# A change to a kernel

A Trainium2 kernel in raw Bass. Each change is traced through the code before it is run; then its result is given, and at the end why.

## The inputs

The reference program's inputs, by name, type and shape:

~~~text
x: float32 [2, 256, 64, 64]
L0_conv_w_qkv: float32 [768, 256]
L0_conv_w_proj: float32 [256, 256]
L1_conv_g_w: float32 [256, 256]
L1_conv_g_b: float32 [256]
L1_conv_theta_w: float32 [64, 64]
L1_conv_theta_b: float32 [64]
L1_conv_phi_w: float32 [64, 192]
L1_conv_phi_b: float32 [64]
L1_conv_W_w: float32 [256, 256]
L1_conv_W_b: float32 [256]
L1_conv_bn_gamma: float32 [256]
L1_conv_bn_beta: float32 [256]
L1_conv_bn_mean: float32 [256]
L1_conv_bn_var: float32 [256]
~~~

## The kernel

This version passes the check below. Parts that the changes do not touch are left out, as marked.

~~~python
from contextlib import ExitStack
import concourse.bass as bass
from concourse import mybir
ALU = mybir.AluOpType
ACT = mybir.ActivationFunctionType
AX = mybir.AxisListType
F32 = mybir.dt.float32
F16 = mybir.dt.float16
B, C, H, W = 2, 256, 64, 64
N = H * W
CT = C // 128
HEADS, D = 8, 32
G = 4
NG = HEADS // G
CH = 512
NC = N // CH
JT = N // 128
CM = C // 4
M = N // 4
MT = M // 128
EPS = 1e-5
QS = 16.0
MW = 1024.0
SCORE = 1.0 / (QS * QS * float(D) ** 0.5)
RING = 4
SIZES = [3, 3, 2, 3, 3, 2] * 8
NOPS = len(SIZES)
UNITS = JT * G
STARTS = [sum(SIZES[:o]) for o in range(NOPS)]
SUM_PE = [5, 12, 19, 29, 30, 31]
SUM_V = [j for j in range(JT) if j not in SUM_PE]
def adds_through(j):
    return max(1, sum(1 for t in SUM_V if t <= j) - 1)
ADDS = adds_through(JT - 1)
DONE_BY = [next(o for o in range(NOPS) if STARTS[o] + SIZES[o] >= G * (j + 1)) for j in range(JT)]
assert sum(SIZES) == UNITS and SUM_V[:2] == [0, 1]
def conv_seq(nc, x, wqkv, wproj, gw, gb, tw, tb, pw, pb, ww, wb, bn_g, bn_b, bn_m, bn_v, out, o_dram, l_dram, r_dram):
    x_v = x.rearrange("b (t p) n -> b p t n", p=128)
    out_v = out.rearrange("b (t p) n -> b p t n", p=128)
    o_v = o_dram.rearrange("b (t p) n -> b p t n", p=128)
    with ExitStack() as root:
        used = {}
        def unique(name):
            used[name] = used.get(name, 0) + 1
            return name if used[name] == 1 else f"{name}_{used[name]}"
        def sb(ctx, name, shape, dt=F32):
            return ctx.enter_context(nc.sbuf_tensor(unique(name), shape, dt))
        def sem(ctx, name):
            return ctx.enter_context(nc.semaphore(unique(name)))
        bank = [root.enter_context(nc.psum_tensor(f"bank{i}", [128, 1536], F32)) for i in range(2)]
        psOL = root.enter_context(nc.psum_tensor("psOL", [128, 2 * CH], F32))
        psO, psL = psOL[:, 0:CH], psOL[:, CH:2 * CH]
        def slot(i):
            return bank[i % 6 // 3][:, (i % 3) * CH:(i % 3 + 1) * CH]
        wq_sb = sb(root, "wq_sb", [128, CT, 3 * C])
# ... lines 56 to 61 left out
        tb_sb = sb(root, "tb_sb", [CM, 2])
        sA = sb(root, "sA", [128, CT, 3])
        epsc = sb(root, "epsc", [128, 1])
        ident = sb(root, "ident", [128, 128])
        ones = sb(root, "ones", [128, 128])
        X = sb(root, "X", [128, CT, N])
        def end_phase(ctx, sems):
            with nc.Block() as block:
                @block.gpsimd
                def _(pool):
                    for s in sems:
                        pool.sem_clear(s)
        with ExitStack() as ctx:
            s_w = sem(ctx, "s_w")
            s_zero = sem(ctx, "s_zero")
            s_id = sem(ctx, "s_id")
            s_sq = sem(ctx, "s_sq")
            s_bn = sem(ctx, "s_bn")
            loads = [(wq_sb[:], wqkv.rearrange("(t p) o -> p t o", p=128)),
                     (wp_sb[:], wproj.rearrange("(t p) o -> p t o", p=128)),
                     (gw_sb[:], gw.rearrange("(t p) o -> p t o", p=128)),
                     (ww_sb[:], ww.rearrange("(t p) o -> p t o", p=128))]
            small = [(tw_sb[0:CM, :], tw), (pw_sb[CM:128, 0, :], pw[0:128 - CM, :]),
                     (pw_sb[:, 1, :], pw[128 - CM:, :]),
                     (tb_sb[:, 0:1], tb.rearrange("(p a) -> p a", a=1)),
# ... lines 87 to 90 left out
            with nc.Block() as block:
                @block.sync
                def _(sp):
                    for dst, src in loads:
                        sp.dma_start(dst, src).then_inc(s_w, 16)
                    sp.wait_ge(s_zero, 2)
                    for dst, src in small:
                        sp.dma_start(dst, src).then_inc(s_w, 16)
                    sp.wait_ge(s_w, 16 * (len(loads) + len(small)))
                @block.gpsimd
                def _(pool):
                    nc.gpsimd.memset(ident[:], 0.0).then_inc(s_id, 1)
                    pool.wait_ge(s_id, 1)
                    nc.gpsimd.affine_select(out=ident[:], in_=ident[:], compare_op=ALU.not_equal, fill=1.0,
                                            base=0, pattern=[[-1, 128]], channel_multiplier=1).then_inc(s_id, 1)
                    pool.wait_ge(s_id, 2)
                @block.vector
                def _(dve):
                    nc.vector.memset(tw_sb[:], 0.0).then_inc(s_zero, 1)
                    nc.vector.memset(pw_sb[:, 0, :], 0.0).then_inc(s_zero, 1)
                    nc.vector.memset(ones[:], 1.0)
                    dve.wait_ge(s_w, 16 * (len(loads) + len(small)))
                    nc.vector.tensor_scalar(sA[:, :, 0], col[:, :, 5], EPS, None, ALU.add).then_inc(s_bn, 1)
                    dve.wait_ge(s_bn, 1)
                    nc.vector.reciprocal(sA[:, :, 1], sA[:, :, 0]).then_inc(s_bn, 1)
                    dve.wait_ge(s_sq, 1)
                    nc.vector.tensor_tensor(sA[:, :, 1], sA[:, :, 0], col[:, :, 2], ALU.mult).then_inc(s_bn, 1)
                    nc.vector.tensor_tensor(col[:, :, 6], col[:, :, 1], col[:, :, 4], ALU.subtract).then_inc(s_bn, 1)
                    dve.wait_ge(s_bn, 4)
                    nc.vector.tensor_tensor(col[:, :, 7], col[:, :, 6], sA[:, :, 1], ALU.mult).then_inc(s_bn, 1)
                    dve.wait_ge(s_bn, 5)
                    nc.vector.tensor_tensor(sA[:, :, 2], col[:, :, 7], col[:, :, 3], ALU.add).then_inc(s_bn, 1)
                    dve.wait_ge(s_bn, 6)
                @block.scalar
                def _(act):
                    act.wait_ge(s_bn, 2)
                    nc.scalar.activation(sA[:, :, 0], sA[:, :, 1], ACT.Sqrt).then_inc(s_sq, 1)
            end_phase(ctx, [s_w, s_zero, s_id, s_sq, s_bn])
        def layer0(b):
            with ExitStack() as ctx:
                Qst = sb(ctx, "Qst", [128, G, N], F16)
                Kst = sb(ctx, "Kst", [128, G, N], F16)
                V = sb(ctx, "V", [128, JT, C])
                s_x = sem(ctx, "s_x")
                s_pad = sem(ctx, "s_pad")
                s_mm = sem(ctx, "s_mm")
                s_ev = sem(ctx, "s_ev")
                s_hi = sem(ctx, "s_hi")
                with nc.Block() as block:
                    @block.sync
                    def _(sp):
                        for t in range(CT):
                            sp.dma_start(X[:, t, :], x_v[b, :, t, :]).then_inc(s_x, 16)
                    @block.gpsimd
                    def _(pool):
                        nc.gpsimd.memset(Qst[96:128, :, :], 0.0)
                        nc.gpsimd.memset(Kst[96:128, :, :], 0.0).then_inc(s_pad, 1)
                        pool.wait_ge(s_pad, 1)
                        nc.gpsimd.memset(Kst[96:97, :, :], MW).then_inc(s_pad, 1)
                        pool.wait_ge(s_pad, 2)
                    @block.tensor
                    def _(pe):
                        pe.wait_ge(s_x, 16 * CT)
                        for j in range(JT):
                            if j >= 6:
                                pe.wait_ge(s_ev, j - 5)
                            for t in range(CT):
                                last = nc.tensor.matmul(slot(j)[:, 0:C], X[:, t, j * 128:(j + 1) * 128],
                                                        wq_sb[:, t, 2 * C:3 * C], start=(t == 0), stop=(t == CT - 1))
                            last.then_inc(s_mm, 1)
                    @block.vector
                    def _(dve):
                        for j in range(JT):
                            dve.wait_ge(s_mm, j + 1)
                            nc.vector.tensor_copy(V[:, j, :], slot(j)[:, 0:C]).then_inc(s_ev, 1)
                        dve.wait_ge(s_ev, JT)
                end_phase(ctx, [s_x, s_pad, s_mm, s_ev])
                for g in range(NG):
                    with ExitStack() as c2:
                        hi = [sb(c2, f"hi{k}", [128, N], F16) for k in range(2)]
                        lo = [sb(c2, f"lo{k}", [128, N], F16) for k in range(2)]
                        s_st = sem(c2, "s_st")
                        with nc.Block() as block:
                            @block.tensor
                            def _(pe):
                                for u in range(2 * NC):
                                    k, c = divmod(u, NC)
                                    if u >= 6:
                                        pe.wait_ge(s_ev, u - 5)
                                    for t in range(CT):
                                        w = wq_sb[:, t, k * C + g * 128:k * C + (g + 1) * 128]
                                        last = nc.tensor.matmul(slot(u), w, X[:, t, c * CH:(c + 1) * CH],
                                                                start=(t == 0), stop=(t == CT - 1))
                                    last.then_inc(s_mm, 1)
                            @block.scalar
                            def _(act):
                                for u in range(2 * NC):
                                    k, c = divmod(u, NC)
                                    act.wait_ge(s_mm, u + 1)
                                    nc.scalar.activation(hi[k][:, c * CH:(c + 1) * CH], slot(u), ACT.Copy,
                                                         scale=QS).then_inc(s_hi, 1)
                            @block.vector
                            def _(dve):
                                for u in range(2 * NC):
                                    k, c = divmod(u, NC)
                                    dve.wait_ge(s_hi, u + 1)
                                    nc.vector.scalar_tensor_tensor(
                                        out=lo[k][:, c * CH:(c + 1) * CH], in0=slot(u), scalar=QS,
                                        in1=hi[k][:, c * CH:(c + 1) * CH],
                                        op0=ALU.mult, op1=ALU.subtract).then_inc(s_ev, 1)
                            @block.sync
                            def _(sp):
                                n = 0
                                for k, dst, parts in ((0, Qst, (hi[0], lo[0], hi[0])), (1, Kst, (hi[1], hi[1], lo[1]))):
                                    sp.wait_ge(s_ev, NC * (k + 1))
                                    for h in range(G):
                                        for r, part in enumerate(parts):
                                            sp.dma_start(dst[r * D:(r + 1) * D, h, :],
                                                         part[h * D:(h + 1) * D, :]).then_inc(s_st, 16)
                                            n += 16
                                sp.wait_ge(s_st, n)
                        end_phase(c2, [s_mm, s_ev, s_hi, s_st])
                    with ExitStack() as c2:
                        mp = sb(c2, "mp", [128, G, JT, 3])
                        mcol = sb(c2, "mcol", [128, G * JT])
                        mrow = sb(c2, "mrow", [128, 128], F16)
                        s_s = sem(c2, "s_s")
                        s_m = sem(c2, "s_m")
                        s_t = sem(c2, "s_t")
                        s_r = sem(c2, "s_r")
                        parts = [(0, 3), (3, 6), (6, 8)]
                        n_it = G * len(parts)
                        with nc.Block() as block:
                            @block.tensor
                            def _(pe):
                                with pe.Fori(0, JT) as it:
                                    for h in range(G):
                                        for k, (c0, c1) in enumerate(parts):
                                            o = h * 3 + k
                                            pe.wait_ge(s_m, it * n_it + o + 1)
                                            for c in range(c0, c1):
                                                last = nc.tensor.matmul(
                                                    bank[o % 2][:, (c - c0) * CH:(c - c0 + 1) * CH],
                                                    Qst[0:96, h, bass.ds(it * 128, 128)],
                                                    Kst[0:96, h, c * CH:(c + 1) * CH], start=True, stop=True)
                                            last.then_inc(s_s, 1)
                                pe.wait_ge(s_t, 1)
                                nc.tensor.transpose(psL[:, 0:128], mcol[:, :], ident[:, :]).then_inc(s_s, 1)
                            @block.vector
                            def _(dve):
                                dve.sem_inc(s_m, 2)
                                with dve.Fori(0, JT) as it:
                                    for h in range(G):
                                        for k, (c0, c1) in enumerate(parts):
                                            o = h * 3 + k
                                            dve.wait_ge(s_s, it * n_it + o + 1)
                                            nc.vector.tensor_reduce(
                                                mp[:, h, bass.ds(it, 1), k], bank[o % 2][:, 0:(c1 - c0) * CH],
                                                AX.X, ALU.max).then_inc(s_m, 1)
                                dve.wait_ge(s_m, 2 + JT * n_it)
                                nc.vector.tensor_reduce(mcol[:, :], mp[:].rearrange("p h i k -> p (h i) k"),
                                                        AX.X, ALU.max).then_inc(s_t, 1)
                                dve.wait_ge(s_s, JT * n_it + 1)
                                nc.vector.tensor_scalar(mrow[:, :], psL[:, 0:128], -1.0 / MW, None,
                                                        ALU.mult).then_inc(s_t, 1)
                            @block.sync
                            def _(sp):
                                sp.wait_ge(s_t, 2)
                                for h in range(G):
                                    sp.dma_start(Qst[96:97, h, :], mrow[h * JT:(h + 1) * JT, :]).then_inc(s_r, 16)
                                sp.wait_ge(s_r, 16 * G)
                        end_phase(c2, [s_s, s_m, s_t, s_r])
                    with ExitStack() as c2:
                        P = sb(c2, "P", [128, RING * G, CH])
                        acc = sb(c2, "acc", [128, G, CH])
                        OL = sb(c2, "OL", [128, 2 * CH])
# ... lines 267 to 274 left out
                        with nc.Block() as block:
                            @block.tensor
                            def _(pe):
                                def scores(before, o, c):
                                    if before is not None:
                                        pe.wait_ge(s_exp, before)
                                    for k in range(SIZES[o]):
                                        j, h = divmod(STARTS[o] + k, G)
                                        last = nc.tensor.matmul(bank[o % 2][:, k * CH:(k + 1) * CH],
                                                                Kst[:, h, j * 128:(j + 1) * 128],
                                                                Qst[:, h, bass.ds(c * CH, CH)], start=True, stop=True)
                                    last.then_inc(s_ready, 1)
                                def sums(src, first, last):
                                    for h in range(G):
                                        mm = nc.tensor.matmul(psL[h * D:(h + 1) * D, :], ones[:, 0:D], src(h),
                                                              start=first, stop=last)
                                    return mm
                                def values(c, j):
                                    pe.wait_ge(s_exp, c * NOPS + DONE_BY[j] + 1)
                                    if j == 0:
                                        pe.wait_ge(s_free, c + 1)
                                    for h in range(G):
                                        last = nc.tensor.matmul(psO[h * D:(h + 1) * D, :],
                                                                V[:, j, g * 128 + h * D:g * 128 + (h + 1) * D],
                                                                P[:, (j % RING) * G + h, :],
                                                                start=(j == 0), stop=(j == JT - 1))
                                    if j in SUM_PE:
                                        last = sums(lambda h: P[:, (j % RING) * G + h, :], j == SUM_PE[0], j == JT - 1)
                                    last.then_inc(s_pv, 1)
                                    if j == JT - 2:
                                        pe.wait_ge(s_add, (c + 2) * ADDS)
                                        sums(lambda h: acc[:, h, :], False, False).then_inc(s_accr, 1)
                                def chunk(c, go_on):
                                    nxt = 0
                                    for o in range(NOPS):
                                        if o + 2 < NOPS:
                                            scores(c * NOPS + o + 1, o + 2, c)
                                        elif go_on:
                                            scores(c * NOPS + o + 1, o + 2 - NOPS, c + 1)
                                        while nxt < JT and DONE_BY[nxt] <= o:
                                            values(c, nxt)
                                            nxt += 1
                                for o in range(2):
                                    scores(None, o, 0)
                                with pe.Fori(0, NC - 1) as c:
                                    chunk(c, True)
                                chunk(NC - 1, False)
                            @block.scalar
                            def _(act):
                                with act.Fori(0, NC) as c:
                                    for o in range(NOPS):
                                        act.wait_ge(s_ready, c * NOPS + o + 1)
                                        u0 = STARTS[o]
                                        j0, j1 = u0 // G, (u0 + SIZES[o] - 1) // G
                                        if j0 != j1 or u0 % G == 0:
                                            act.wait_ge(s_pv, c * JT + j1 + 1)
                                            if j1 >= RING:
                                                act.wait_ge(s_add, (c + 1) * ADDS + adds_through(j1 - RING))
                                            else:
                                                act.wait_ge(s_add, c * ADDS + adds_through(j1 - RING + JT))
                                        r = u0 % (RING * G)
                                        s3 = bank[o % 2][:, 0:SIZES[o] * CH].rearrange("p (u n) -> p u n", n=CH)
                                        nc.scalar.activation(P[:, r:r + SIZES[o], :], s3, ACT.Exp,
                                                             scale=SCORE).then_inc(s_exp, 1)
                            @block.vector
                            def _(dve):
                                dve.sem_inc(s_pv, RING)
                                dve.sem_inc(s_add, ADDS)
                                dve.sem_inc(s_accr, 1)
                                dve.sem_inc(s_free, 1)
                                dve.sem_inc(s_out, 32)
                                with dve.Fori(0, NC) as c:
                                    for n, j in enumerate(SUM_V[1:]):
                                        dve.wait_ge(s_exp, c * NOPS + DONE_BY[j] + 1)
                                        new = P[:, (j % RING) * G:(j % RING + 1) * G, :]
                                        if n == 0:
                                            dve.wait_ge(s_accr, c + 1)
                                            old = P[:, 0:G, :]
                                        else:
                                            dve.wait_ge(s_add, (c + 1) * ADDS + n)
                                            old = acc[:]
                                        nc.vector.tensor_tensor(acc[:], old, new, ALU.add).then_inc(s_add, 1)
                                    dve.wait_ge(s_pv, RING + (c + 1) * JT)
                                    dve.wait_ge(s_out, 32 * (c + 1))
                                    nc.vector.tensor_copy(OL[:], psOL[:]).then_inc(s_free, 1)
                            @block.sync
                            def _(sp):
                                with sp.Fori(0, NC) as c:
                                    sp.wait_ge(s_free, c + 2)
                                    sp.dma_start(o_dram[b, g * 128:(g + 1) * 128, bass.ds(c * CH, CH)],
                                                 OL[:, 0:CH]).then_inc(s_out, 16)
                                    sp.dma_start(l_dram[b, g * G:(g + 1) * G, bass.ds(c * CH, CH)],
                                                 OL[0:128:D, CH:2 * CH]).then_inc(s_out, 16)
                                sp.wait_ge(s_out, 32 * (NC + 1))
                        end_phase(c2, [s_ready, s_exp, s_pv, s_add, s_accr, s_free, s_out])
        def layer1(b):
            with ExitStack() as ctx:
                O = sb(ctx, "O", [128, CT, N])
                T = sb(ctx, "T", [128, N])
# ... lines 374 to 377 left out
                with ExitStack() as c2:
                    R = sb(c2, "R", [128, CT, N])
                    L = sb(c2, "L", [128, HEADS * N // 128])
# ... lines 381 to 383 left out
                    with nc.Block() as block:
                        @block.sync
                        def _(sp):
                            sp.dma_start(L[:], l_dram[b].rearrange("h (a n) -> (h a) n", n=HEADS * N // 128)
                                         ).then_inc(s_l, 16)
                            for t in range(CT):
                                sp.dma_start(O[:, t, :], o_v[b, :, t, :]).then_inc(s_in, 16)
                            sp.wait_ge(s_rec, 1)
                            sp.dma_start(r_dram[b].rearrange("h (a n) -> (h a) n", n=HEADS * N // 128),
                                         Li[:]).then_inc(s_l, 16)
                            sp.wait_ge(s_l, 32)
                            for h in range(HEADS):
                                sp.dma_start(R[h % G * D:(h % G + 1) * D, h // G, :],
                                             r_dram[b, h:h + 1, :].broadcast_to([D, N])).then_inc(s_in, 16)
                        @block.vector
                        def _(dve):
                            dve.wait_ge(s_l, 16)
                            nc.vector.reciprocal(Li[:], L[:]).then_inc(s_rec, 1)
                            dve.wait_ge(s_in, 16 * (CT + HEADS))
                            for c in range(NC):
                                cs = slice(c * CH, (c + 1) * CH)
                                nc.vector.tensor_tensor(O[:, :, cs], O[:, :, cs], R[:, :, cs], ALU.mult
                                                        ).then_inc(s_norm, 1)
                            for u in range(NC * CT):
                                c, t = divmod(u, CT)
                                cs = slice(c * CH, (c + 1) * CH)
                                dve.wait_ge(s_mm, u + 1)
                                nc.vector.tensor_tensor(X[:, t, cs], X[:, t, cs], slot(u), ALU.add
                                                        ).then_inc(s_ev, 1)
                            dve.wait_ge(s_ev, NC * CT)
                        @block.tensor
                        def _(pe):
                            for u in range(NC * CT):
                                c, t = divmod(u, CT)
                                pe.wait_ge(s_norm, c + 1)
                                if u >= 6:
                                    pe.wait_ge(s_ev, u - 5)
                                for k in range(CT):
                                    last = nc.tensor.matmul(slot(u), wp_sb[:, k, t * 128:(t + 1) * 128],
                                                            O[:, k, c * CH:(c + 1) * CH],
                                                            start=(k == 0), stop=(k == CT - 1))
                                last.then_inc(s_mm, 1)
                    end_phase(c2, [s_in, s_rec, s_mm, s_ev, s_l, s_norm])
                Ph = sb(ctx, "Ph", [128, M])
                GT = sb(ctx, "GT", [128, MT, C])
                s_pad = sem(ctx, "s_pad1")
                with ExitStack() as c2:
# ... lines 431 to 433 left out
                    UN = 4
                    with nc.Block() as block:
                        @block.gpsimd
                        def _(pool):
                            nc.gpsimd.memset(T[CM:128, :], 0.0)
                            nc.gpsimd.memset(Ph[CM:128, :], 0.0).then_inc(s_pad, 1)
                            pool.wait_ge(s_pad, 1)
                            nc.gpsimd.memset(Ph[CM:CM + 1, :], 1.0).then_inc(s_pad, 1)
                            pool.wait_ge(s_pad, 2)
                        @block.tensor
                        def _(pe):
                            for u in range(UN * NC):
                                c, k = divmod(u, UN)
                                cs = slice(c * CH, (c + 1) * CH)
                                if u >= 6:
                                    pe.wait_ge(s_ev, u - 5)
                                if k == 0:
                                    last = nc.tensor.matmul(slot(u)[0:CM, :], tw_sb[:], X[:, 0, cs], start=True, stop=True)
                                else:
                                    for t in range(CT):
                                        w = pw_sb[:, t, :] if k == 1 else gw_sb[:, t, (k - 2) * 128:(k - 1) * 128]
                                        last = nc.tensor.matmul(slot(u)[0:CM if k == 1 else 128, :], w, X[:, t, cs],
                                                                start=(t == 0), stop=(t == CT - 1))
                                last.then_inc(s_mm, 1)
                            pe.wait_ge(s_ev, UN * NC)
                            for m in range(MT):
                                if m >= 6:
                                    pe.wait_ge(s_ev, UN * NC + m - 5)
                                for t in range(CT):
                                    last = nc.tensor.matmul(slot(m)[:, 0:C], Gp[:, t, m * 128:(m + 1) * 128],
                                                            ww_sb[:, t, :], start=(t == 0), stop=(t == CT - 1))
                                last.then_inc(s_mm, 1)
                        @block.vector
                        def _(dve):
                            pools = 0
                            for u in range(UN * NC):
                                c, k = divmod(u, UN)
                                dve.wait_ge(s_mm, u + 1)
                                if k == 0:
                                    nc.vector.tensor_scalar(T[0:CM, c * CH:(c + 1) * CH], slot(u)[0:CM, :],
                                                            tb_sb[:, 0:1], None, ALU.add).then_inc(s_ev, 1)
                                    continue
                                P0 = CM if k == 1 else 128
                                q = CH // 4
                                tmp = pooled[0:P0, pools % 2, :]
                                src = slot(u)[0:P0, :].rearrange("p (a u b v) -> p a b u v", u=2, v=2, b=W // 2)
                                nc.vector.tensor_reduce(tmp.rearrange("p (a b) -> p a b", b=W // 2), src, AX.XY,
                                                        ALU.max).then_inc(s_pool, 1)
                                pools += 1
                                dve.wait_ge(s_pool, pools)
                                dst = Ph[0:CM, c * q:(c + 1) * q] if k == 1 else Gp[:, k - 2, c * q:(c + 1) * q]
                                bias = tb_sb[:, 1:2] if k == 1 else col[:, k - 2, 0:1]
                                nc.vector.tensor_scalar(dst, tmp, bias, None, ALU.add).then_inc(s_ev, 1)
                            for m in range(MT):
                                dve.wait_ge(s_mm, UN * NC + m + 1)
                                nc.vector.tensor_copy(GT[:, m, :], slot(m)[:, 0:C]).then_inc(s_ev, 1)
                            dve.wait_ge(s_ev, UN * NC + MT)
                    end_phase(c2, [s_pad, s_pool, s_mm, s_ev])
                R1 = sb(ctx, "R1", [128, N])
                with ExitStack() as c2:
# ... lines 494 to 501 left out
                    with nc.Block() as block:
                        @block.tensor
                        def _(pe):
                            for i in range(JT):
                                if i >= 2:
                                    pe.wait_ge(s_e, i - 1)
                                for k in range(M // CH):
                                    last = nc.tensor.matmul(bank[i % 2][:, k * CH:(k + 1) * CH],
                                                            T[:, i * 128:(i + 1) * 128],
                                                            Ph[:, k * CH:(k + 1) * CH], start=True, stop=True)
                                last.then_inc(s_mm, 1)
                            pe.wait_ge(s_n, JT + 1)
                            nc.tensor.transpose(psL[0:2 * JT, 0:128], stat[:].rearrange("p k i -> p (k i)"),
                                                ident[:, :]).then_inc(s_mm, 1)
                        @block.vector
                        def _(dve):
                            for i in range(JT):
                                dve.wait_ge(s_mm, i + 1)
                                nc.vector.tensor_reduce(mx[:, i:i + 1], bank[i % 2][:, 0:M], AX.X, ALU.max
                                                        ).then_inc(s_ev, 1)
                                dve.wait_ge(s_ev, i + 1)
                                nc.vector.tensor_scalar(stat[:, 0, i:i + 1], mx[:, i:i + 1], -1.0, None, ALU.mult
                                                        ).then_inc(s_n, 1)
                            dve.wait_ge(s_e, JT)
                            nc.vector.reciprocal(stat[:, 1, :], l1[:]).then_inc(s_n, 1)
                            dve.wait_ge(s_mm, JT + 1)
                            nc.vector.tensor_copy(statT[:], psL[0:2 * JT, 0:128]).then_inc(s_n, 1)
                        @block.scalar
                        def _(act):
                            for i in range(JT):
                                act.wait_ge(s_n, i + 1)
                                if i:
                                    act.wait_ge(s_e, i)
                                nc.scalar.activation(junk[:], bank[i % 2][:, 0:M], ACT.Exp, bias=stat[:, 0, i:i + 1],
                                                     accum_out=l1[:, i:i + 1]).then_inc(s_e, 1)
                        @block.sync
                        def _(sp):
                            sp.wait_ge(s_n, JT + 2)
                            sp.dma_start(T[CM:CM + 1, :], statT[0:JT, :]).then_inc(s_row, 16)
                            sp.dma_start(r_dram[b, 0:1, :].rearrange("a (i n) -> (a i) n", n=128),
                                         statT[JT:2 * JT, :]).then_inc(s_row, 16)
                            sp.wait_ge(s_row, 32)
                            sp.dma_start(R1[:], r_dram[b, 0:1, :].broadcast_to([128, N])).then_inc(s_row, 16)
                            sp.wait_ge(s_row, 48)
                    end_phase(c2, [s_mm, s_ev, s_e, s_n, s_row])
                with ExitStack() as c2:
                    PT = sb(c2, "PT", [128, 2, MT, CH])
# ... lines 549 to 554 left out
                    s_z = sem(c2, "s_z")
                    s_res = sem(c2, "s_res")
                    s_st = sem(c2, "s_st1")
                    SZ = [3, 3, 2]
# ... lines 559 to 583 left out
                        def _(act):
                            with act.Fori(0, NC // 2) as i:
                                for p in range(2):
                                    act.wait_ge(s_y, i * 4 + 2 * p + 2)
                                    for k in range(3):
                                        o = 3 * p + k
                                        act.wait_ge(s_s, i * 6 + o + 1)
                                        nc.scalar.activation(
                                            PT[:, p, 3 * k:3 * k + SZ[k], :],
                                            bank[o % 2][:, 0:SZ[k] * CH].rearrange("p (u n) -> p u n", n=CH),
                                            ACT.Exp).then_inc(s_e, 1)
                        @block.vector
                        def _(dve):
                            dve.sem_inc(s_e, 2)
                            dve.sem_inc(s_y, 4)
                            dve.sem_inc(s_yf, 2)
                            dve.sem_inc(s_st, 16)
                            with dve.Fori(0, NC // 2) as i:
                                for p in range(2):
                                    ns = bass.ds(i * 2 * CH + p * CH, CH)
                                    for t in range(CT):
                                        n = 2 * p + t
                                        dve.wait_ge(s_y, i * 4 + n + 5)
                                        nc.vector.scalar_tensor_tensor(
                                            out=z[:, t, :], in0=psOL[:, t * CH:(t + 1) * CH], scalar=sA[:, t, 1:2],
                                            in1=R1[:, ns], op0=ALU.mult, op1=ALU.mult).then_inc(s_yf, 1)
                                        dve.wait_ge(s_yf, i * 4 + n + 3)
                                        dve.wait_ge(s_st, i * 64 + 16 * (n + 1))
                                        nc.vector.scalar_tensor_tensor(
                                            out=res[:, t, :], in0=z[:, t, :], scalar=sA[:, t, 2:3],
                                            in1=X[:, t, ns], op0=ALU.add, op1=ALU.add).then_inc(s_res, 1)
                        @block.sync
                        def _(sp):
                            with sp.Fori(0, NC // 2) as i:
                                for p in range(2):
                                    for t in range(CT):
                                        sp.wait_ge(s_res, i * 4 + 2 * p + t + 1)
                                        sp.dma_start(out_v[b, :, t, bass.ds(i * 2 * CH + p * CH, CH)],
                                                     res[:, t, :]).then_inc(s_st, 16)
                            sp.wait_ge(s_st, 16 * (CT * NC + 1))
# ... lines 624 to 627 left out
def kernel(**inputs):
# ... lines 629 to 637 left out
    for name in names:
# ... lines 639 to 645 left out
        args.append(nc.dram_tensor(f"in_{name}", a.shape, _mybir.dt.from_np(a.dtype), kind="ExternalInput").ap())
    args.append(nc.dram_tensor("out", (B, C, N), _mybir.dt.float32, kind="ExternalOutput").ap())
    args.append(nc.dram_tensor("att_out", (B, C, N), _mybir.dt.float32, kind="Internal").ap())
    args.append(nc.dram_tensor("att_sum", (B, HEADS, N), _mybir.dt.float32, kind="Internal").ap())
    args.append(nc.dram_tensor("att_inv", (B, HEADS, N), _mybir.dt.float32, kind="Internal").ap())
# ... lines 651 to 654 left out
~~~

## The check

Each version is built for the chip and then run in the instruction-level simulator with its race detector on. The run must end, and the outputs must be finite and agree with the reference within bounds. A version can fail by a data race, a semaphore race, a deadlock, NaN or inf, wrong values, a read of memory that it has not written, or a refusal by the build. The simulator fills memory that was never written with NaN and refuses most reads of bytes that still belong to an earlier tile.

## Change 1, to the kernel above

~~~diff
--- before.py
+++ after.py
@@ -6,6 +6,8 @@
 AX = mybir.AxisListType
 F32 = mybir.dt.float32
 F16 = mybir.dt.float16
+BF16 = mybir.dt.bfloat16
+I32 = mybir.dt.int32
 B, C, H, W = 2, 256, 64, 64
 N = H * W
 CT = C // 128
@@ -21,18 +23,21 @@
 EPS = 1e-5
 QS = 16.0
 MW = 1024.0
+LIMIT = 60.0
 SCORE = 1.0 / (QS * QS * float(D) ** 0.5)
-RING = 4
+RING = 8
 SIZES = [3, 3, 2, 3, 3, 2] * 8
 NOPS = len(SIZES)
 UNITS = JT * G
 STARTS = [sum(SIZES[:o]) for o in range(NOPS)]
-SUM_PE = [5, 12, 19, 29, 30, 31]
+SUM_PE = [10, 20, 30, 31]
 SUM_V = [j for j in range(JT) if j not in SUM_PE]
 def adds_through(j):
     return max(1, sum(1 for t in SUM_V if t <= j) - 1)
 ADDS = adds_through(JT - 1)
 DONE_BY = [next(o for o in range(NOPS) if STARTS[o] + SIZES[o] >= G * (j + 1)) for j in range(JT)]
+TAKE_AT = [min(NOPS - 1, 6 * (j // 4) + (2, 3, 5, 6)[j % 4]) for j in range(JT)]
+assert all(t >= d for t, d in zip(TAKE_AT, DONE_BY))
 assert sum(SIZES) == UNITS and SUM_V[:2] == [0, 1]
 def conv_seq(nc, x, wqkv, wproj, gw, gb, tw, tb, pw, pb, ww, wb, bn_g, bn_b, bn_m, bn_v, out, o_dram, l_dram, r_dram):
     x_v = x.rearrange("b (t p) n -> b p t n", p=128)
@@ -65,6 +70,10 @@
         ident = sb(root, "ident", [128, 128])
         ones = sb(root, "ones", [128, 128])
         X = sb(root, "X", [128, CT, N])
+        heads = sb(root, "heads", [128, 128], BF16)
+        nmax = sb(root, "nmax", [128, 2 * NC])
+        bound = sb(root, "bound", [128, 4])
+        safe = sb(root, "safe", [1, 1], I32)
         def end_phase(ctx, sems):
             with nc.Block() as block:
                 @block.gpsimd
@@ -77,6 +86,7 @@
             s_id = sem(ctx, "s_id")
             s_sq = sem(ctx, "s_sq")
             s_bn = sem(ctx, "s_bn")
+            s_hd = sem(ctx, "s_hd")
             loads = [(wq_sb[:], wqkv.rearrange("(t p) o -> p t o", p=128)),
                      (wp_sb[:], wproj.rearrange("(t p) o -> p t o", p=128)),
                      (gw_sb[:], gw.rearrange("(t p) o -> p t o", p=128)),
@@ -109,6 +119,12 @@
                     nc.vector.memset(tw_sb[:], 0.0).then_inc(s_zero, 1)
                     nc.vector.memset(pw_sb[:, 0, :], 0.0).then_inc(s_zero, 1)
                     nc.vector.memset(ones[:], 1.0)
+                    nc.vector.memset(heads[:], 0.0).then_inc(s_hd, 1)
+                    dve.wait_ge(s_hd, 1)
+                    for h in range(G):
+                        last = nc.vector.memset(heads[h * D:(h + 1) * D, h * D:(h + 1) * D], 1.0)
+                    last.then_inc(s_hd, 1)
+                    dve.wait_ge(s_hd, 2)
                     dve.wait_ge(s_w, 16 * (len(loads) + len(small)))
                     nc.vector.tensor_scalar(sA[:, :, 0], col[:, :, 5], EPS, None, ALU.add).then_inc(s_bn, 1)
                     dve.wait_ge(s_bn, 1)
@@ -125,12 +141,12 @@
                 def _(act):
                     act.wait_ge(s_bn, 2)
                     nc.scalar.activation(sA[:, :, 0], sA[:, :, 1], ACT.Sqrt).then_inc(s_sq, 1)
-            end_phase(ctx, [s_w, s_zero, s_id, s_sq, s_bn])
+            end_phase(ctx, [s_w, s_zero, s_id, s_sq, s_bn, s_hd])
         def layer0(b):
             with ExitStack() as ctx:
                 Qst = sb(ctx, "Qst", [128, G, N], F16)
                 Kst = sb(ctx, "Kst", [128, G, N], F16)
-                V = sb(ctx, "V", [128, JT, C])
+                V = sb(ctx, "V", [128, JT, G * D])
                 s_x = sem(ctx, "s_x")
                 s_pad = sem(ctx, "s_pad")
                 s_mm = sem(ctx, "s_mm")
@@ -141,6 +157,7 @@
                     def _(sp):
                         for t in range(CT):
                             sp.dma_start(X[:, t, :], x_v[b, :, t, :]).then_inc(s_x, 16)
+                        sp.wait_ge(s_x, 16 * CT)
                     @block.gpsimd
                     def _(pool):
                         nc.gpsimd.memset(Qst[96:128, :, :], 0.0)
@@ -148,56 +165,112 @@
                         pool.wait_ge(s_pad, 1)
                         nc.gpsimd.memset(Kst[96:97, :, :], MW).then_inc(s_pad, 1)
                         pool.wait_ge(s_pad, 2)
-                    @block.tensor
-                    def _(pe):
-                        pe.wait_ge(s_x, 16 * CT)
-                        for j in range(JT):
-                            if j >= 6:
-                                pe.wait_ge(s_ev, j - 5)
-                            for t in range(CT):
-                                last = nc.tensor.matmul(slot(j)[:, 0:C], X[:, t, j * 128:(j + 1) * 128],
-                                                        wq_sb[:, t, 2 * C:3 * C], start=(t == 0), stop=(t == CT - 1))
-                            last.then_inc(s_mm, 1)
-                    @block.vector
-                    def _(dve):
-                        for j in range(JT):
-                            dve.wait_ge(s_mm, j + 1)
-                            nc.vector.tensor_copy(V[:, j, :], slot(j)[:, 0:C]).then_inc(s_ev, 1)
-                        dve.wait_ge(s_ev, JT)
-                end_phase(ctx, [s_x, s_pad, s_mm, s_ev])
+                end_phase(ctx, [s_x, s_pad])
                 for g in range(NG):
                     with ExitStack() as c2:
                         hi = [sb(c2, f"hi{k}", [128, N], F16) for k in range(2)]
                         lo = [sb(c2, f"lo{k}", [128, N], F16) for k in range(2)]
+                        sq = [sb(c2, f"sq{k}", [128, CH], BF16) for k in range(2)]
                         s_st = sem(c2, "s_st")
+                        s_sq = sem(c2, "s_sqr")
+                        s_nm = sem(c2, "s_nm")
+                        s_nx = sem(c2, "s_nx")
+                        s_vm = sem(c2, "s_vm")
+                        s_ve = sem(c2, "s_ve")
+                        s_b = sem(c2, "s_b")
+                        s_z = sem(c2, "s_z")
+                        NU = 2 * NC
                         with nc.Block() as block:
                             @block.tensor
                             def _(pe):
-                                for u in range(2 * NC):
+                                def norms(u):
+                                    pe.wait_ge(s_sq, u + 1)
+                                    if u >= 1:
+                                        pe.wait_ge(s_nx, u)
+                                    nc.tensor.matmul(psL, heads[:], sq[u % 2][:], start=True, stop=True
+                                                     ).then_inc(s_nm, 1)
+                                for u in range(NU):
                                     k, c = divmod(u, NC)
                                     if u >= 6:
                                         pe.wait_ge(s_ev, u - 5)
+                                        pe.wait_ge(s_sq, u - 5)
                                     for t in range(CT):
                                         w = wq_sb[:, t, k * C + g * 128:k * C + (g + 1) * 128]
                                         last = nc.tensor.matmul(slot(u), w, X[:, t, c * CH:(c + 1) * CH],
                                                                 start=(t == 0), stop=(t == CT - 1))
                                     last.then_inc(s_mm, 1)
+                                    if u >= 2:
+                                        norms(u - 2)
+                                norms(NU - 2)
+                                norms(NU - 1)
+                                pe.wait_ge(s_ev, NU)
+                                for q in range(JT // 4):
+                                    if q >= 6:
+                                        pe.wait_ge(s_ve, q - 5)
+                                    for r in range(4):
+                                        j = 4 * q + r
+                                        for t in range(CT):
+                                            last = nc.tensor.matmul(
+                                                slot(q)[:, r * 128:(r + 1) * 128], X[:, t, j * 128:(j + 1) * 128],
+                                                wq_sb[:, t, 2 * C + g * 128:2 * C + (g + 1) * 128],
+                                                start=(t == 0), stop=(t == CT - 1))
+                                    last.then_inc(s_vm, 1)
+                                    if q == 1:
+                                        pe.wait_ge(s_b, 2)
+                                        nc.tensor.transpose(psO[0:1, 0:128], bound[:, 2:3], ident[:, :]).then_inc(s_nm, 1)
                             @block.scalar
                             def _(act):
-                                for u in range(2 * NC):
+                                for u in range(NU):
                                     k, c = divmod(u, NC)
                                     act.wait_ge(s_mm, u + 1)
                                     nc.scalar.activation(hi[k][:, c * CH:(c + 1) * CH], slot(u), ACT.Copy,
                                                          scale=QS).then_inc(s_hi, 1)
+                                    if u >= 2:
+                                        act.wait_ge(s_nm, u - 1)
+                                    nc.scalar.activation(sq[u % 2][:], slot(u), ACT.Square).then_inc(s_sq, 1)
+                                for q in range(1, JT // 4, 2):
+                                    act.wait_ge(s_vm, q + 1)
+                                    act.wait_ge(s_ve, q)
+                                    nc.scalar.copy(V[:, 4 * q:4 * q + 4, :].rearrange("p j n -> p (j n)"), slot(q)
+                                                   ).then_inc(s_ve, 1)
                             @block.vector
                             def _(dve):
-                                for u in range(2 * NC):
+                                def largest(u):
+                                    dve.wait_ge(s_nm, u + 1)
+                                    nc.vector.tensor_reduce(nmax[:, u:u + 1], psL, AX.X, ALU.max).then_inc(s_nx, 1)
+                                for u in range(NU):
                                     k, c = divmod(u, NC)
                                     dve.wait_ge(s_hi, u + 1)
                                     nc.vector.scalar_tensor_tensor(
                                         out=lo[k][:, c * CH:(c + 1) * CH], in0=slot(u), scalar=QS,
                                         in1=hi[k][:, c * CH:(c + 1) * CH],
                                         op0=ALU.mult, op1=ALU.subtract).then_inc(s_ev, 1)
+                                    if u >= 2:
+                                        largest(u - 2)
+                                largest(NU - 2)
+                                largest(NU - 1)
+                                dve.wait_ge(s_nx, NU)
+                                nc.vector.tensor_reduce(bound[:, 0:2], nmax[:].rearrange("p (k c) -> p k c", k=2),
+                                                        AX.X, ALU.max).then_inc(s_b, 1)
+                                dve.wait_ge(s_b, 1)
+                                nc.vector.tensor_tensor(bound[:, 2:3], bound[:, 0:1], bound[:, 1:2], ALU.mult
+                                                        ).then_inc(s_b, 1)
+                                dve.wait_ge(s_nm, NU + 1)
+                                nc.vector.tensor_reduce(bound[0:1, 3:4], psO[0:1, 0:128], AX.X, ALU.max).then_inc(s_b, 1)
+                                dve.wait_ge(s_b, 3)
+                                nc.vector.tensor_scalar(safe[:], bound[0:1, 3:4], LIMIT * LIMIT * D, None, ALU.is_le
+                                                        ).then_inc(s_b, 1)
+                                for q in range(0, JT // 4, 2):
+                                    dve.wait_ge(s_vm, q + 1)
+                                    if q:
+                                        dve.wait_ge(s_ve, q)
+                                    nc.vector.tensor_copy(V[:, 4 * q:4 * q + 4, :].rearrange("p j n -> p (j n)"), slot(q)
+                                                          ).then_inc(s_ve, 1)
+                                dve.wait_ge(s_b, 4)
+                            @block.gpsimd
+                            def _(pool):
+                                nc.gpsimd.memset(Qst[96:97, :, :], 0.0).then_inc(s_z, 1)
+                                pool.wait_ge(s_z, 1)
                             @block.sync
                             def _(sp):
                                 n = 0
@@ -209,8 +282,9 @@
                                                          part[h * D:(h + 1) * D, :]).then_inc(s_st, 16)
                                             n += 16
                                 sp.wait_ge(s_st, n)
-                        end_phase(c2, [s_mm, s_ev, s_hi, s_st])
-                    with ExitStack() as c2:
+                        end_phase(c2, [s_mm, s_ev, s_hi, s_st, s_sq, s_nm, s_nx, s_vm, s_ve, s_b, s_z])
+                    known_safe = nc.values_load(safe[0:1, 0:1], min_val=0, max_val=1)
+                    with ExitStack() as c2, nc.If(known_safe < 1):
                         mp = sb(c2, "mp", [128, G, JT, 3])
                         mcol = sb(c2, "mcol", [128, G * JT])
                         mrow = sb(c2, "mrow", [128, 128], F16)
@@ -295,7 +369,7 @@
                                         pe.wait_ge(s_free, c + 1)
                                     for h in range(G):
                                         last = nc.tensor.matmul(psO[h * D:(h + 1) * D, :],
-                                                                V[:, j, g * 128 + h * D:g * 128 + (h + 1) * D],
+                                                                V[:, j, h * D:(h + 1) * D],
                                                                 P[:, (j % RING) * G + h, :],
                                                                 start=(j == 0), stop=(j == JT - 1))
                                     if j in SUM_PE:
@@ -311,7 +385,7 @@
                                             scores(c * NOPS + o + 1, o + 2, c)
                                         elif go_on:
                                             scores(c * NOPS + o + 1, o + 2 - NOPS, c + 1)
-                                        while nxt < JT and DONE_BY[nxt] <= o:
+                                        while nxt < JT and TAKE_AT[nxt] == o:
                                             values(c, nxt)
                                             nxt += 1
                                 for o in range(2):
~~~

### Trace

1. The hunks, in order.
   - Constants: BF16, I32, LIMIT; RING 4→8; SUM_PE [10, 20, 30, 31]; TAKE_AT.
   - Root buffers: `heads`, `nmax`, `bound`, `safe`.
   - Setup: `heads` memsets with `s_hd`, which joins the clears.
   - `layer0`: V becomes [128, 32, 128]; the V fill leaves the first block; SP waits on `s_x`.
   - Projection block: `sq`, norms in psL, V in slots 0..5, a transpose into psO, and semaphores s_sq, s_nm, s_nx, s_vm, s_ve, s_b, s_z; Pool zeroes Qst row 96.
   - Maximum phase: placed under `nc.If(known_safe < 1)`.
   - Attention: V index; `TAKE_AT[nxt] == o`.

2. Constants. SUM_V has 28 members, so ADDS = 27, equal to len(SUM_V[1:]). SIZES accumulate 3, 6, 8, 11, 14, 16, so DONE_BY starts 1, 2, 4, 5, 7. TAKE_AT starts 2, 3, 5, 6, 8 and ends 44, 45, 47, 47. Each is at or above DONE_BY and none decreases, so the `==` loop takes every j, with 30 and 31 both at o = 47.

3. Space in the attention phase, per partition. X 32768, Qst 32768, Kst 32768, V 16384, P 32·512·4 = 65536, acc 8192, OL 4096: 192512 bytes. Root buffers: wq 6144; wp, gw, ww about 2048 each; tw 256; pw 512; ident and ones 1024; heads 256; small ones about 200: near 14.5 KB. The sum is about 207050 bytes, against the roughly 208 KiB = 212992 that the Trainium skill's SBUF page gives as usable. The left-out declarations make a few root sizes inferred, but their uses fix them closely. It fits.

4. Setup. `heads` is zeroed, `s_hd` is waited on at 1, four 32×32 blocks get 1.0, and `s_hd` is waited on at 2. The blocks start at partitions 0, 32, 64, 96. The clear of s_hd follows the block.

5. First block removal. PE's wait on s_x went with the V fill; does anything read X early? `sp.wait_ge(s_x, 16 * CT)` holds the block until both loads land. s_mm and s_ev are no longer touched there, so they enter g = 0 at zero.

6. Norm pipeline at u = 0, 2, 8, 15. ACT writes sq[0], sq[1] without waits; at u = 2 it waits s_nm ≥ 1, so norms(0) has read sq[0]. PE issues norms(0) after projection 2, with s_sq ≥ 1. At u = 8 PE waits s_ev ≥ 3 and s_sq ≥ 3, so both readers of slot 2 are finished; norms(6) waits s_sq ≥ 7 and s_nx ≥ 6, so psL is read before it is rewritten. `largest(5)` runs on DVE after lo(7), which needs hi(7), which follows Square(6), which needs norms(4). Each dependence points to an earlier index, so there is no cycle. After the loop norms(14) and norms(15) bring s_nm to 16.

7. Who else reads slot(u) while Square reads it? ACT increments s_hi after hi(u), then issues `activation(sq[u % 2][:], slot(u), ACT.Square)`. DVE, released by the same s_hi, reads `in0=slot(u)`. Nothing orders these two reads of one bank on all four quadrants. The bytes are only read, so there is no data race in the ordinary sense. The Trainium skill's PSUM page does say that on silicon two engines reading one bank × quadrant at once collide, reads against reads included. Whether the simulator's detector applies this to two readers is not shown by the printed lines; it stays an open risk.

8. Values in `sq`. Squares of the unscaled q and k in bf16 against a bf16 `heads`: both operands have one dtype and the sum is fp32 in psL. out[m, n] is the squared norm of the head that owns m. `nmax` columns 0..7 are q and 8..15 are k; "(k c)" with k=2 matches. bound[:, 2] is |q|²|k|² per head, compared with 3600·32, which means |q||k|/√32 ≤ 60. e^60 ≈ 1e26 and 4096 such terms remain finite in fp32, as does e^-60 as a divisor, so skipping the maximum is numerically sound. bf16 rounding moves the bound by well under one per cent.

9. Reduction chain. DVE waits s_nx ≥ 16, s_b ≥ 1, then multiplies. PE at q = 1 waits s_b ≥ 2 and transposes bound[:, 2:3], fully written, into psO[0:1, 0:128]; s_nm becomes 17. DVE waits 17, reduces to bound[0:1, 3:4], waits s_b ≥ 3 and writes `safe`. PE is at most held at q = 6 by s_ve ≥ 1, which comes after the transpose it has already issued. No deadlock.

10. V in slots. `pe.wait_ge(s_ev, NU)` plus s_sq ≥ 16 inside norms(15) frees all six slots. Each slot gets four column groups of 128 in one bank. The start of group r+1 clears the bank's bits, but group r has finished both its matmuls, and the data stays. q = 6 waits s_ve ≥ 1 for slot 0; q = 7 waits 2 for slot 1.

11. Can s_ve be met by different increments, since DVE and ACT both raise it? DVE q=0 gives 1; ACT q=1 waits 1 and gives 2; DVE q=2 waits 2; and so on to ACT q=7, which waits 7 and gives 8. The two alternate strictly, so each count has one author.

12. The increment to 8 has no waiter, although s_ve is cleared in `end_phase` and V[:, 28:32, :] is read later. This needs the block's end to drain ACT. The setup block's `memset(ones[:], 1.0)` carries no increment, but later waits on DVE follow it, so it proves little. The Block's exit code is not printed. A second Block stands before the reader, and the clear sits after the first Block's join. It is a moderate risk.

13. Pool's memset of Qst[96:97] beside SP's DMAs into Qst rows 0..95: different partitions. s_z is waited on at 1. Kst row 96 holds 1024, so its product with zero adds nothing. If the branch is taken, mrow overwrites the row by DMA after these blocks.

14. The branch. `safe` is written under s_b = 4, waited on by DVE, and two blocks end before `values_load`. The If closes before c2 releases its buffers and semaphores, and `end_phase` for s_s, s_m, s_t, s_r is inside it, so a skipped branch leaves them untouched. mp, mcol, mrow have no reader outside.

15. Ring of 8. ACT before j1 = 8 in chunk 0 waits s_pv ≥ 9 = 8 + values(0), and s_add ≥ 27 + adds_through(0) = 28, the add that reads slots 0 and 1. In chunk 1 at j1 = 7 it waits s_pv ≥ 40, all 32 values of chunk 0, and s_add ≥ 27 + adds_through(31) = 54. Both are correct. r = u0 % 32 never straddles, since 12 ops fill 32 units.

16. Late values. PE at iteration o waits exp o, whose ring need is values(j1−8), taken some nine or more ops earlier. At o = 47, values(30) waits s_add ≥ (c+2)·27; the last add is j = 29 and needs only exp 44. sums run 10 (start), 20, 30, acc, 31 (stop). values(c+1, 0) waits s_free ≥ c+2, after the OL copy. No cycle.

17. Weighing. The slot, ring and counter arithmetic closes everywhere. The riskiest new access is Square's read of slot(u) beside DVE's read; against overwriting it is closed by `pe.wait_ge(s_sq, u - 5)`, while the two readers stay unordered, a bank conflict only if the detector counts reads. Next is the last V copy, which leans on the block's end. Neither is a certain failure, and a pass is forecast.

Verdict before the run: it passes the check (chance of passing: 64 in 100).

### Result

The version failed with a data race.

~~~text
PsumBankConflict: PSUM bank conflict (core 0): DVE READ(bank0) and the earlier Activation READ(bank0) both use PSUM bank 0, partitions 0-31, and nothing orders them: the earlier instruction is Activation instruction #3 and engine DVE is only synchronized with Activation instructions through #2.
Prior Instruction I-390 : ACT Activation out=[dt.bfloat16@sq0_set:[[512, 128], [1, 512]]] in=[dt.float32@bank0_set:[[1536, 128], [1, 512]], 0, 1, 0] func=ActivationFunctionType.Square  update:S[s_sqr]++1
Current Instruction I-465 : DVE TensorScalarPtr wait:S[s_hi]>=1 out=[dt.float16@lo0_set:[[4096, 128], [1, 512]]] in=[dt.float32@bank0_set:[[1536, 128], [1, 512]], 16, dt.float16@hi0_set:[[4096, 128], [1, 512]]] op0=AluOpType.mult reverse0=False op1=AluOpType.subtract reverse1=False apply_transpose=False is_tensor_scalar_addr=False is_scalar_tensor_tensor=True is_tensor_tensor_scan=False negate_second_output=False  update:S[s_ev]++1
~~~

## Trying a fix

Step 7 found it: Activation instruction #3, Square on I-390, and the DVE I-465 both read bank 0, while `s_hi` covers Activation only through #2. DVE must also wait for `s_sq`; `s_hi` stays for `hi`, and one line in the loop serves every `u`.

~~~diff
--- before.py
+++ after.py
@@ -242,4 +242,5 @@
                                     k, c = divmod(u, NC)
                                     dve.wait_ge(s_hi, u + 1)
+                                    dve.wait_ge(s_sq, u + 1)
                                     nc.vector.scalar_tensor_tensor(
                                         out=lo[k][:, c * CH:(c + 1) * CH], in0=slot(u), scalar=QS,
~~~

With `s_sq` at `u + 1`, Square(u) has finished before DVE reads slot(u). Square(u) needs norms(u-2), which needs largest(u-3), issued after lo(u-1); every dependence points to an earlier index, so no cycle arises. No space or counter changes. The main hidden risk is the last `V` copy on ACT, whose increment of `s_ve` to 8 has no waiter and relies on the block's end. The branch is a smaller risk. Chance of passing: 77 in 100.

The patched version passed the check.

The run confirms that the added wait removes the conflict and that nothing deadlocks; the patched version was not run on a chip. It cures the fault: every DVE read of `slot(u)` now follows Square. Given up is the overlap of `lo` with Square for one `u`. `pe.wait_ge(s_sq, u - 5)` now repeats what `s_ev` implies. The pass does not show whether the branch for the maximum ran.

## Why change 1 failed

The deciding rule is in the message: two engines use one bank and quadrant and nothing orders them, reads against reads included; the Trainium skill's PSUM page says that two such accesses at the same time collide. That page measured colliding readers mostly getting wrong data and the run ending with status 1004. On a chip, harm needs the two reads to overlap in time. Before the change ACT's only read of the slot was the Copy that raises the semaphore DVE waits for.

The trace in hindsight. Step 7 found the exact pair and gave the page's rule, then left it as "an open risk" because the detector's treatment of two readers was not printed. The check's text does not name PSUM bank conflicts, and only the result shows that one counts as a data race; but the page names read with read. In the earlier version DVE needed its wait on `s_hi` for `hi` in any case, so that wait did not show how the detector treats two readers. Step 17 then ranked a collision with no ordering on any path as "Neither is a certain failure".

Step 11's claim that each `s_ve` count has one author holds. Step 6's order argument protects the slot against PE overwriting it, not against a second reader, so it closed a different question.

Step 12's worry about the last V copy is not what failed; the patched version leaves those copies as they were and passes the check.

To carry over. When a change adds an access to PSUM on one engine, check that it is ordered against every access by another engine to the same bank and quadrant, reads against reads included. A semaphore increment does not cover an instruction that its engine issues after it, as Square came after the increment of `s_hi`.
